# A change to a kernel

A Trainium2 kernel in Tile. Each change is traced through the code before it is run; then its result is given, and at the end why.

## The kernel

This version passes the check below. Parts that the changes do not touch are left out, as marked.

~~~python
from contextlib import ExitStack
import numpy as np
import concourse.bass as bass
import concourse.tile as tile
from concourse import mybir
from concourse._compat import with_exitstack
F32 = mybir.dt.float32
FPR = mybir.dt.float32r
BF16 = mybir.dt.bfloat16
I32 = mybir.dt.int32
AF = mybir.ActivationFunctionType
ALU = mybir.AluOpType
AX = mybir.AxisListType
P = 128
T = 512
C = 256
NT = T // P
NH = 16
HD = 16
LAT = 32
INNER = 512
ND = INNER // P
NS = 16
DTR = 64
FF = 704
HF = FF // 2
NEG = -1.0e30
_PRE = "L0_attn_a_", "L0_attn_b_", "L0_ffn_"
def shape_constants():
# ... lines 30 to 33 left out
    cos = np.tile(cos.T, (4, 1))
    sin = np.tile(sin.T, (4, 1))
# ... lines 36 to 39 left out
    lo = np.where(p[None, :] < p[:, None], NEG, 0.0).astype(np.float32)
# ... lines 41 to 52 left out
def tile_hybrid(ctx: ExitStack, tc: tile.TileContext, w: dict, consts: bass.AP, out: bass.AP):
    nc = tc.nc
    V, S, G, PE = nc.vector, nc.scalar, nc.gpsimd, nc.tensor
    x_in = w["x"]
    B = x_in.shape[0]
    _, offs = shape_constants()
    cp = ctx.enter_context(tc.tile_pool(name="cp", bufs=1))
    wk = ctx.enter_context(tc.tile_pool(name="wk", bufs=2))
    ps = ctx.enter_context(tc.tile_pool(name="ps", bufs=4, space=bass.MemoryType.PSUM))
    dr = ctx.enter_context(tc.tile_pool(name="dr", bufs=2, space=bass.MemoryType.DRAM))
    cnt = [0]
    TB = 5
    TC = 6
    NH4 = 3
    NKS = 1
    def const(shape, dt, tag):
        return cp.tile(shape, dt, tag=tag, name=tag)
    def work(shape, dt, tag, bufs=2):
        cnt[0] += 1
        return wk.tile(shape, dt, tag=tag, name=f"{tag}_{cnt[0]}", bufs=bufs)
    BANKS = {"pa": 2, "pb": 3, "pp": 1, "y0": 1, "y1": 1}
    def psum(tag="pb"):
        cnt[0] += 1
        return ps.tile([P, 512], F32, tag=tag, name=f"{tag}_{cnt[0]}", bufs=BANKS[tag])
    def mm(o, L, R, start=True, stop=True, **kw):
        if isinstance(L, tuple):
            PE.matmul(o, L[0], R[0], start=start, stop=False, **kw)
            PE.matmul(o, L[0], R[1], start=False, stop=False, **kw)
            PE.matmul(o, L[1], R[0], start=False, stop=stop, **kw)
        else:
            PE.matmul(o, L, R, start=start, stop=stop, **kw)
    nkeep = offs["up"][0]
# ... lines 85 to 88 left out
    def cview(n):
        o, k = offs[n]
        return cst[:, o : o + k]
# ... lines 92 to 94 left out
    idb = const([P, P], BF16, "idb")
    upb = const([P, P], BF16, "upb")
# ... lines 97 to 104 left out
    def transpose(o, i, n=None):
        k = i.shape[0]
        PE.transpose(o, i, ident[:k, :k])
    def split_rows(dst, row, n):
        hl = work([1, 2, 512], FPR, "h", NH4)
        S.copy(hl[:, 0, :n], row)
        V.tensor_tensor(hl[:, 1, :n], row, hl[:, 0, :n].bitcast(F32), ALU.subtract)
        nc.sync.dma_start(dst[0:1, :n].bitcast(F32), hl[:, 0, :n].bitcast(F32))
        nc.sync.dma_start(dst[1:2, :n].bitcast(F32), hl[:, 1, :n].bitcast(F32))
    wv = [const([P, 2, 256], FPR, f"wv{i}") for i in range(2)]
    wcp = const([P, 2, 256], F32, "wcp")
    bf2 = const([2, C], FPR, "bf2")
    bcol = const([P, 4, 4], F32, "bcol")
    wqk_d = dr.tile([4, 4, P, 2, 2, P], F32, tag="wqkd", name="wqk_d", bufs=1)
    win_d = dr.tile([8, P, 2, P], F32, tag="wind", name="win_d", bufs=1)
    wqkT = const([P, P], F32, "wqkT")
    wqkb = const([P, 1], F32, "wqkb")
    VW = HD + 1
    vs = const([P, NT, NH * VW + 16], F32, "vs")
    G.memset(vs, 1.0)
    ksts = [const([98, 4, T], FPR, f"kst{i}") for i in range(NKS)]
    for kst in ksts:
        V.tensor_copy(kst[96:98, :, :], ones[96:98, 0:1, None].to_broadcast([2, 4, T]))
    def prep_attention():
        caw = work([P, 6, C], F32, "u", 2)
# ... lines 130 to 146 left out
        nc.sync.dma_start(l2r, w["l2o_w"].rearrange("d l -> l d"), allow_slow_non_contiguous=True)
        k2n = work([LAT, HD], F32, "k2n", 1)
        nc.sync.dma_start(k2n, w["kv2l_w"])
        k2b = work([LAT, 1], F32, "k2b", 1)
        nc.sync.dma_start(k2b, w["kv2l_b"].rearrange("(d o) -> d o", o=1), allow_slow_non_contiguous=True)
        lbc = work([P, 2], F32, "lbc", 1)
        for h in range(4):
            s = slice(h * LAT, (h + 1) * LAT)
            nc.sync.dma_start(lbc[s, 0:1], w["q2l_b"].rearrange("(d o) -> d o", o=1), allow_slow_non_contiguous=True)
            nc.sync.dma_start(lbc[s, 1:2], w["kv2l_b"].rearrange("(d o) -> d o", o=1), allow_slow_non_contiguous=True)
        cpb = work([1, C], F32, "tmp", TB)
        nc.sync.dma_start(cpb, w["cproj_b"].rearrange("(o d) -> o d", o=1))
        isq = float(np.float32(LAT) ** np.float32(-0.5))
        V.tensor_scalar(wqkb, wqkb, isq, None, ALU.mult)
        V.tensor_scalar(wqr, wqr, isq, None, ALU.mult)
        def blockdiag(dst, src, mask, n, k):
            V.tensor_tensor(
                dst.rearrange("p (h k) -> p h k", h=n),
                src[:, None, :].to_broadcast([P, n, k]),
                mask[:, :, None].to_broadcast([P, n, k]),
                ALU.mult,
            )
# ... lines 169 to 175 left out
        V.tensor_copy(k2e.rearrange("p (h k) -> p h k", h=8), k2n[:, None, :].to_broadcast([LAT, 8, HD]))
        V.tensor_copy(l2e.rearrange("p (h k) -> p h k", h=8), l2r[:, None, :].to_broadcast([LAT, 8, HD]))
        pm = psum()
        PE.matmul(pm[:, :HD], k2e, l2r, start=True, stop=True)
        msb = work([P, HD], F32, "msb", 1)
        V.tensor_copy(msb, pm[:, :HD])
        bdm = work([P, P], F32, "hff", 2)
        blockdiag(bdm, msb, m8, 8, HD)
        for half in range(2):
            for q, (bd, base) in enumerate(((bdq, 0), (bdk, 2))):
                st = [work([P, 2, 2, 2, P], FPR, "h", NH4) for _ in range(2)]
                for ct in range(2):
                    o = psum()
                    PE.matmul(o[:, :256], caw[:, base + half, ct * P : (ct + 1) * P], bd, start=True, stop=True)
                    og = o[:, :256].rearrange("p (g l) -> p g l", g=2)
                    oe = og.rearrange("p g (l two) -> p g l two", two=2)
                    wr = work([P, 2, P], F32, "tmp", TB)
                    we = wr.rearrange("p g (l two) -> p g l two", two=2)
                    V.tensor_scalar(we[:, :, :, 0], oe[:, :, :, 1], -1.0, None, ALU.mult)
                    V.tensor_copy(we[:, :, :, 1], oe[:, :, :, 0])
                    for r, src in ((0, og), (1, wr)):
                        S.copy(st[r][:, :, 0, ct, :], src)
                        V.tensor_tensor(st[r][:, :, 1, ct, :], src, st[r][:, :, 0, ct, :].bitcast(F32), ALU.subtract)
                for r in range(2):
                    for g in range(2):
                        nc.sync.dma_start(wqk_d[2 * q + r, half * 2 + g], st[r][:, g].bitcast(F32))
            for ct in range(2):
                o = psum()
                PE.matmul(o[:, :P], caw[:, 4 + half, ct * P : (ct + 1) * P], bdm, start=True, stop=True)
                hs = slice(half * P, (half + 1) * P)
                S.copy(wv[0][:, ct, hs], o[:, :P])
                V.tensor_tensor(wv[1][:, ct, hs], o[:, :P], wv[0][:, ct, hs].bitcast(F32), ALU.subtract)
        for q, (bd, base) in enumerate(((bdq, 0), (bdk, 2))):
            for g in range(4):
                o = psum()
                PE.matmul(o[:, 0:1], bd[:, (g % 2) * P : (g % 2 + 1) * P], cab[:, base + g // 2 : base + g // 2 + 1],
                          start=True, stop=True)
                V.tensor_tensor(bcol[:, 2 * q, g : g + 1], o[:, 0:1], lbc[:, q : q + 1], ALU.add)
            o = psum()
            PE.matmul(o[:, 0:4], rot, bcol[:, 2 * q, :], start=True, stop=True)
            V.tensor_copy(bcol[:, 2 * q + 1, :], o[:, 0:4])
        cpw = work([P, 2, C], F32, "tmp", TB)
        nc.sync.dma_start(cpw, w["cproj_w"].rearrange("(a p) c -> p a c", p=P))
        for ct in range(2):
# ... lines 220 to 228 left out
        for half in range(2):
# ... lines 230 to 233 left out
        for half in range(2):
# ... lines 235 to 237 left out
        split_rows(bf2, row[:, :C], C)
    def newton_rsqrt(dst, v, n, th):
        q = work([P, n], F32, "nrq" + th, 2)
        V.tensor_scalar(dst.bitcast(I32), v.bitcast(I32), -0.5, 1597463007.0, ALU.mult, ALU.add)
        for _ in range(3):
            V.tensor_tensor(q, dst, dst, ALU.mult)
            V.tensor_tensor(q, q, v, ALU.mult)
            V.tensor_scalar(q, q, -0.5, 1.5, ALU.mult, ALU.add)
            V.tensor_tensor(dst, dst, q, ALU.mult)
    def layernorm(dst, src, th=""):
        st = work([P, NT, 6], F32, "lnst" + th, 2)
        mv = work([P, NT, 2], F32, "lnmv" + th, 2)
        for i in range(NT):
            V.bn_stats(st[:, i, :], src[:, i, :])
        for i in range(NT):
            V.bn_aggr(mv[:, i, :], st[:, i, :])
        ve = work([P, NT], F32, "lnve" + th, 2)
        r = work([P, NT], F32, "lnr" + th, 2)
        V.tensor_scalar(ve, mv[:, :, 1], 1e-5, None, ALU.add)
        newton_rsqrt(r, ve, NT, th)
        nm = work([P, NT], F32, "lnnm" + th, 2)
        V.tensor_tensor(nm, mv[:, :, 0], r, ALU.mult)
        V.tensor_scalar(nm, nm, -1.0, None, ALU.mult)
        for i in range(NT):
            S.activation(dst[:, i, :], src[:, i, :], AF.Identity, bias=nm[:, i : i + 1], scale=r[:, i : i + 1])
    def token_transpose(dst, src, lo=None, tag="pb"):
        for ct in range(2):
            o = psum(tag)
            for i in range(NT):
                transpose(o[:, i * P : (i + 1) * P], src[:, i, ct * P : (ct + 1) * P])
            S.copy(dst[:, ct, :], o)
            if lo is not None:
                V.tensor_tensor(lo[:, ct, :], o, dst[:, ct, :].bitcast(F32), ALU.subtract)
    def attention(b, scr):
        xn = work([P, NT, C], F32, "xn", 1)
        nc.sync.dma_start(xn, x_in[b].rearrange("(a p) c -> p a c", p=P))
        layernorm(xn, xn)
        yield
        xT = [work([P, 2, T], FPR, "xT", 1), work([P, 2, T], FPR, "xTl", 1)]
        token_transpose(xT[0], xn, xT[1], "pa")
        for i in range(NT):
            o = psum("pa")
            ti = slice(i * P, (i + 1) * P)
            for ct in range(2):
                mm(o[:, :C], (xT[0][:, ct, ti], xT[1][:, ct, ti]), (wv[0][:, ct, :], wv[1][:, ct, :]), start=(ct == 0), stop=(ct == 1))
            S.copy(vs[:, i, : NH * VW].rearrange("p (h d) -> p h d", h=NH)[:, :, :HD],
                   o[:, :C].rearrange("p (h d) -> p h d", h=NH))
        y = work([P, NT, NH, HD], F32, "xn", 1)
        yield
        for g in range(4):
            yield from attention_group(b, g, xT, y)
        for i in range(NT):
            yf = y[:, i].rearrange("p h d -> p (h d)")
            o = psum("pa")
            for ct in range(2):
                transpose(o[:, ct * P : (ct + 1) * P], yf[:, ct * P : (ct + 1) * P])
            yT = work([P, 2, P], F32, "yT", 2)
            S.copy(yT.rearrange("p a t -> p (a t)"), o[:, :C])
            o = psum("pa")
            for ct in range(2):
                mm(o[:, :C], yT[:, ct, :], wcp[:, ct, :], start=(ct == 0), stop=False)
            PE.matmul(o[:, :C], onesr, bf2[:, :C], start=False, stop=True)
            xr = work([P, C], F32, "yT", 2)
            nc.sync.dma_start(xr, x_in[b, i * P : (i + 1) * P, :])
            V.tensor_tensor(xr, o[:, :C], xr, ALU.add)
            nc.sync.dma_start(scr["x1"][i * P : (i + 1) * P, :], xr)
            yield
    def roped(xT, g, q):
        ts_ = []
        for r, tab in ((0, cos_t), (1, sin_t)):
            wp = work([P, 2, 2, P], FPR, "wp", 2)
            nc.sync.dma_start(wp.bitcast(F32), wqk_d[2 * q + r, g])
            o = psum("pa")
            for ct in range(2):
                mm(o, (wp[:, 0, ct, :], wp[:, 1, ct, :]), (xT[0][:, ct, :], xT[1][:, ct, :]), start=(ct == 0), stop=(ct == 1))
            t = work([P, T], F32, "tmp", TB)
            V.scalar_tensor_tensor(t, o, bcol[:, 2 * q + r, g : g + 1], tab, ALU.add, ALU.mult)
            ts_.append(t)
        G.tensor_tensor(ts_[0], ts_[0], ts_[1], ALU.add)
        return ts_[0]
    def stack(dst, hl, order, g):
        cnt[0] += 1
        d = dr.tile([4, LAT, 2, T], F32, tag="hld", name=f"hld_{cnt[0]}", bufs=4)
        nc.sync.dma_start(d.rearrange("h l a t -> (h l) a t"), hl.bitcast(F32))
        for r, k in enumerate(order):
            nc.sync.dma_start(dst[r * LAT : (r + 1) * LAT, :, :].bitcast(F32), d[:, :, k, :].rearrange("h l t -> l h t"))
    def attention_group(b, g, xT, y):
        k = roped(xT, g, 1)
        kst = ksts[g % NKS]
        qst = work([98, 4, T], FPR, "qst", NKS)
        hl = work([P, 2, T], FPR, "hl", 1)
        S.copy(hl[:, 0, :], k)
        G.tensor_tensor(hl[:, 1, :], k, hl[:, 0, :].bitcast(F32), ALU.subtract)
        stack(kst, hl, (0, 0, 1), g)
        yield
        q = roped(xT, g, 0)
        o = psum("pa")
        PE.matmul(o, wqkT, q, start=True, stop=True)
        hl = work([P, 2, T], FPR, "hl", 1)
        S.activation(hl[:, 0, :], o, AF.Identity, bias=wqkb[:, 0:1])
        V.scalar_tensor_tensor(hl[:, 1, :], o, wqkb[:, 0:1], hl[:, 0, :].bitcast(F32), ALU.add, ALU.subtract)
        stack(qst, hl, (0, 1, 0), g)
        yield
        M = work([P, 4, NT], F32, "mx", 2)
        def scores(o, j, qt):
            n = (qt + 1) * P
            PE.matmul(o[:, :n], qst[:96, j, qt * P : (qt + 1) * P], kst[:96, j, :n], start=True, stop=False)
            PE.matmul(o[:, qt * P : n], idb, upb, start=False, stop=True)
            V.tensor_reduce(M[:, j, qt : qt + 1], o[:, :n], AX.X, ALU.max, negate=True)
        for j in range(4):
            for qt in range(NT - 1, -1, -1):
                scores(psum("pa"), j, qt)
            yield
        o = psum("pa")
        transpose(o[:16, :P], M.rearrange("p a h -> p (a h)"))
        mhl = work([16, 2, P], FPR, "yT", 2)
        S.copy(mhl[:, 0, :], o[:16, :P])
        V.tensor_tensor(mhl[:, 1, :], o[:16, :P], mhl[:, 0, :].bitcast(F32), ALU.subtract)
        cnt[0] += 1
        md = dr.tile([2, 4, NT, P], F32, tag="md", name=f"md_{cnt[0]}", bufs=4)
        nc.sync.dma_start(md.rearrange("a h q p -> (h q) a p"), mhl.bitcast(F32))
        nc.sync.dma_start(qst[96:98, :, :].bitcast(F32), md.rearrange("a h q p -> a h (q p)"))
        yield
        po = psum("pa")
        for kt in range(NT):
            pts = []
            n = (NT - kt) * P
            for j in range(4):
                o = psum("pa")
                PE.matmul(o[:, :n], kst[:, j, kt * P : (kt + 1) * P], qst[:, j, kt * P :], start=True, stop=False)
                PE.matmul(o[:, :P], idb, lob, start=False, stop=True)
                pt = work([P, T], F32, "pt", 4)
                S.activation(pt[:, :n], o[:, :n], AF.Exp)
                pts.append(pt)
            for j in range(4):
                h = g * 4 + j
                PE.matmul(
                    po[j * 32 : (j + 1) * 32, kt * P :], vs[:, kt, h * VW : h * VW + 32], pts[j][:, :n],
                    start=(kt == 0), stop=(kt == NT - 1), tile_position=(0, j * 32),
                )
            yield
        osb = work([P, T], F32, "tmp", TB)
        S.copy(osb, po)
        o = psum("pa")
        for i in range(NT):
            transpose(o[:, i * P : (i + 1) * P], osb[:, i * P : (i + 1) * P])
        o4 = o.rearrange("p (i h d) -> p i h d", i=NT, h=4)
        rd = work([P, NT, 4, 1], F32, "rd", 2)
        V.reciprocal(rd, o4[:, :, :, HD : HD + 1])
        V.tensor_tensor(y[:, :, g * 4 : (g + 1) * 4, :], o4[:, :, :, :HD], rd.to_broadcast([P, NT, 4, HD]), ALU.mult)
    def fp4(dst, src, n, tag, twice=False, pp=P):
        nb = n // 16
        eng = G
        mx = work([P, FF // 16], F32, "qmx", 2)[:pp, :nb]
        s3 = src.rearrange("p (b k) -> p b k", k=16)
        V.tensor_reduce(mx, s3, AX.X, ALU.max, apply_absolute_value=True)
        ns = work([P, FF // 16], F32, "qns", 2)[:pp, :nb]
        V.tensor_scalar(ns, mx, -1.0 / 6.0, -2e-12 if twice else -1e-12, ALU.mult, ALU.min)
        rs = work([P, FF // 16], F32, "qrs", 2)[:pp, :nb]
        V.reciprocal(rs, ns)
        V.tensor_scalar(rs, rs, 1.0 - 2.0**-23, None, ALU.mult)
        v = work([P, FF], F32, "qv", 2)[:pp, :n]
        a = work([P, FF], F32, "qa", 1)[:pp, :n]
        eng.tensor_tensor(v.rearrange("p (b k) -> p b k", k=16), s3, rs[:, :, None].to_broadcast([pp, nb, 16]), ALU.mult)
        V.tensor_scalar(a.bitcast(I32), v.bitcast(I32), 0x7F800000, None, ALU.bitwise_and)
        V.tensor_scalar(a, a, 1.0, 1.5 * 2.0**22, ALU.max, ALU.mult)
        V.tensor_tensor(v, a, v, ALU.add)
        V.tensor_tensor(v, v, a, ALU.subtract)
        eng.tensor_tensor(dst.rearrange("p (b k) -> p b k", k=16), v.rearrange("p (b k) -> p b k", k=16),
                          ns[:, :, None].to_broadcast([pp, nb, 16]), ALU.mult)
    wgu = const([P, 2, 2, FF], F32, "wgu")
    wdn = const([P, 6, C], F32, "wdn")
    def prep_ffn():
        for k, nm in enumerate(("w_gate", "w_up")):
            for hb in range(2):
                st = work([88, 2, 2, C], F32, "h", NH4)
                nc.sync.dma_start(
                    st.rearrange("p a e c -> p (a e) c"),
                    w[nm][hb * HF : (hb + 1) * HF, :].rearrange("(a p) c -> p a c", p=88),
                )
                for a in range(2):
                    sa = st[:, a].rearrange("p e c -> p (e c)")
                    fp4(sa, sa, 2 * C, "qw", pp=88)
                q = st.rearrange("p a e c -> p (a e c)")
                for ct in range(2):
                    o = psum()
                    for a in range(4):
                        transpose(o[:, a * 88 : (a + 1) * 88], q[:, a * C + ct * P : a * C + (ct + 1) * P])
                    S.copy(wgu[:, ct, k, hb * HF : (hb + 1) * HF], o[:, :HF])
        for a in range(2):
            q = work([P, FF], F32, "hff", 2)
            nc.sync.dma_start(q, w["w_down"][a * P : (a + 1) * P, :])
            fp4(q, q, FF, "qw")
            for half in range(2):
                o = psum()
                for k in range(3):
                    kt = half * 3 + k
                    n = min(P, FF - kt * P)
                    transpose(o[:n, k * P : (k + 1) * P], q[:, kt * P : kt * P + n])
                for k in range(3):
                    kt = half * 3 + k
                    n = min(P, FF - kt * P)
                    S.copy(wdn[:n, kt, a * P : (a + 1) * P], o[:n, k * P : (k + 1) * P])
    def ffn(src, dst):
        xn = work([P, NT, C], F32, "fxn", 1)
        nc.sync.dma_start(xn, src.rearrange("(a p) c -> p a c", p=P))
        layernorm(xn, xn, "f")
        yield
        for i in range(0, NT, 2):
            sl = xn[:, i : i + 2, :].rearrange("p a c -> p (a c)")
            fp4(sl, sl, 2 * C, "qx")
            yield
        xT = work([P, 2, T], F32, "fxT", 1)
        token_transpose(xT, xn)
        hs_ = {}
        for i in range(NT + 1):
            if i < NT:
                h = hs_[i] = work([P, FF], F32, "hff", 2)
                ti = slice(i * P, (i + 1) * P)
                for half in range(2):
                    hs = slice(half * HF, (half + 1) * HF)
                    og, ou = psum(), psum()
                    for k, o in ((0, og), (1, ou)):
                        for ct in range(2):
                            mm(o[:, :HF], xT[:, ct, ti], wgu[:, ct, k, hs], start=(ct == 0), stop=(ct == 1))
                    S.activation(h[:, hs], og[:, :HF], AF.Tanh, scale=0.5)
                    V.scalar_tensor_tensor(h[:, hs], h[:, hs], 1.0, og[:, :HF], ALU.add, ALU.mult)
                    V.tensor_tensor(h[:, hs], h[:, hs], ou[:, :HF], ALU.mult)
                    yield
                fp4(h, h, FF, "qh", twice=True)
                yield
            if i == 0:
                continue
            i -= 1
            q = hs_.pop(i)
            hT = work([P, 6, P], F32, "hT", 1)
            for lo_, hi_ in ((0, 4), (4, 6)):
                o = psum()
                for kt in range(lo_, hi_):
                    n = min(P, FF - kt * P)
                    transpose(o[:n, (kt - lo_) * P : (kt - lo_ + 1) * P], q[:, kt * P : kt * P + n])
                if lo_ == 0:
                    S.copy(hT[:, 0:4, :].rearrange("p a t -> p (a t)"), o)
                else:
                    S.copy(hT[:, 4, :], o[:, :P])
                    S.copy(hT[:64, 5, :], o[:64, P : 2 * P])
            xr = work([P, C], F32, "xrf", 2)
            nc.sync.dma_start(xr, src[i * P : (i + 1) * P, :])
            o = psum()
            for kt in range(6):
                n = min(P, FF - kt * P)
                mm(o[:, :C], hT[:n, kt, :], wdn[:n, kt, :], start=(kt == 0), stop=(kt == 5))
            V.scalar_tensor_tensor(xr, o[:, :C], 0.5, xr, ALU.mult, ALU.add)
            nc.sync.dma_start(dst[i * P : (i + 1) * P, :], xr)
            yield
    bin_ = const([P, 8], F32, "bin")
    binh = const([P, 8], F32, "binh")
    wout_d = dr.tile([P, ND, C], F32, tag="woutd", name="wout_d", bufs=1)
    wxp_d = dr.tile([2, P, ND, 96], F32, tag="wxpd", name="wxp_d", bufs=1)
# ... lines 497 to 500 left out
    NA = 2
    TH = T // 2
# ... lines 503 to 509 left out
    G.memset(dbt, 1.0)
    def prep_mamba():
        gb = work([P, 2, 2], F32, "gb", 1)
        nc.sync.dma_start(gb[:, 0, :], w["gamma"].rearrange("(a p) -> p a", p=P), allow_slow_non_contiguous=True)
        nc.sync.dma_start(gb[:, 1, :], w["beta"].rearrange("(a p) -> p a", p=P), allow_slow_non_contiguous=True)
        o = psum()
        win = work([P, 2, 2 * INNER], F32, "dt", 2)
        nc.sync.dma_start(win, w["in_w"].rearrange("(a p) n -> p a n", p=P))
        for m in range(8):
            for ct in range(2):
                PE.matmul(o[:, m : m + 1], win[:, ct, m * P : (m + 1) * P], gb[:, 1, ct : ct + 1],
                          start=(ct == 0), stop=(ct == 1))
        V.tensor_copy(bin_, o[:, :8])
        V.tensor_scalar(binh, bin_, 0.5, None, ALU.mult)
        for ct in range(2):
            V.tensor_scalar(win[:, ct, :], win[:, ct, :], gb[:, 0, ct : ct + 1], None, ALU.mult)
        nc.sync.dma_start(win_d.rearrange("m p a n -> p a m n"), win.rearrange("p a (m n) -> p a m n", m=8))
        wout = work([P, ND, C], F32, "h", NH4)
        nc.sync.dma_start(wout, w["out_w"].rearrange("(a p) n -> p a n", p=P))
        V.tensor_scalar(wout, wout, 0.5, None, ALU.mult)
        nc.sync.dma_start(wout_d, wout)
        for d, sx in enumerate(("", "_b")):
            wxp = work([P, ND, 96], F32, "tmpA", 3)
            nc.sync.dma_start(wxp, w["xproj_w" + sx].rearrange("(a p) n -> p a n", p=P))
            V.tensor_scalar(wxp, wxp, 0.5, None, ALU.mult)
            V.tensor_scalar(wxp[:, :, DTR : DTR + NS], wxp[:, :, DTR : DTR + NS], 0.5, None, ALU.mult)
            nc.sync.dma_start(wxp_d[d], wxp)
            nc.sync.dma_start(Aneg[:, d], w["A_log" + sx].rearrange("(a p) n -> p a n", p=P))
            nc.sync.dma_start(Dh[:, d, :], w["D_skip" + sx].rearrange("(a p) -> p a", p=P), allow_slow_non_contiguous=True)
            nc.sync.dma_start(cw[:, d], w["conv_w" + sx].rearrange("(a p) k -> p a k", p=P))
            nc.sync.dma_start(cb[:, d, :], w["conv_b" + sx].rearrange("(a p) -> p a", p=P), allow_slow_non_contiguous=True)
        S.activation(Aneg, Aneg, AF.Exp)
        V.tensor_scalar(Aneg, Aneg, -1.0, None, ALU.mult)
        V.tensor_scalar(Dh, Dh, 0.5, None, ALU.mult)
    def conv(d, m, xs, dst):
        def tap(k):
            o = k if d == 0 else 6 - k
            return xs[:, o : o + T]
        acc = work([P, T], F32, "tmpB", TC)
        S.activation(acc, tap(3), AF.Identity, bias=cb[:, d, m : m + 1], scale=cw[:, d, m, 3:4])
        for k in range(3):
            V.scalar_tensor_tensor(acc, tap(k), cw[:, d, m, k : k + 1], acc, ALU.mult, ALU.add)
        S.activation(dst, acc, AF.Tanh, scale=0.5)
        V.scalar_tensor_tensor(dst, dst, 1.0, acc, ALU.add, ALU.mult)
    def mamba_pre(src, scr):
        xn = work([P, NT, C], F32, "fxn", 1)
        nc.sync.dma_start(xn, src.rearrange("(a p) c -> p a c", p=P))
        layernorm(xn, xn, "f")
        for i in range(NT):
            xr = work([P, C], F32, "xrf", 2)
            nc.sync.dma_start(xr, src[i * P : (i + 1) * P, :])
            G.tensor_tensor(xr, xr, xn[:, i, :], ALU.add)
            nc.sync.dma_start(scr["x3"][i * P : (i + 1) * P, :], xr)
        yield
        layernorm(xn, xn, "f")
        xT = work([P, 2, T], F32, "fxT", 1)
        token_transpose(xT, xn)
        yield
        for m in range(8):
            wp = work([P, 2, P], F32, "xrf", 2)
            nc.sync.dma_start(wp, win_d[m])
            o = psum()
            for ct in range(2):
                mm(o, wp[:, ct, :], xT[:, ct, :], start=(ct == 0), stop=(ct == 1))
            if m < ND:
                xs = xsb[m % 2]
                S.activation(xs[:, 3 : 3 + T], o, AF.Identity, bias=bin_[:, m : m + 1])
                yield
                for d in range(2):
                    xb = work([P, T], F32, "tmpB", TC)
                    conv(d, m, xs, xb)
                    nc.sync.dma_start(scr["xc"][4 * d + m], xb)
                    yield
            else:
                th = work([P, T], F32, "tmpB", TC)
                S.activation(th, o, AF.Tanh, bias=binh[:, m : m + 1], scale=0.5)
                zb = work([P, T], F32, "tmpB", TC)
                S.activation(zb, o, AF.Identity, bias=bin_[:, m : m + 1])
                V.scalar_tensor_tensor(zb, th, 1.0, zb, ALU.add, ALU.mult)
                nc.sync.dma_start(scr["sz"][m - ND], zb)
                yield
    def merge(scr):
        gt = []
        for mp in range(2):
            mg = [psum() for _ in range(2)]
            for kt in range(8):
                wp = work([P, 2 * P], F32, "tmpB", TC)
                nc.sync.dma_start(wp, w["merge_w"][kt * P : (kt + 1) * P, mp * 2 * P : (mp + 1) * 2 * P])
                yp = work([P, T], F32, "tmpB", TC)
                nc.sync.dma_start(yp, scr["y"][kt])
                for e in range(2):
                    mm(mg[e], wp[:, e * P : (e + 1) * P], yp, start=(kt == 0), stop=(kt == 7))
            for e in range(2):
                sz = work([P, T], F32, "tmpB", TC)
                nc.sync.dma_start(sz, scr["sz"][2 * mp + e])
                V.tensor_tensor(sz, mg[e], sz, ALU.mult)
                gt.append(sz)
            yield
        wout = work([P, ND, C], F32, "fxT", 1)
        nc.sync.dma_start(wout, wout_d)
        for i in range(NT):
            o = psum()
            xr = work([P, C], F32, "xrf", 2)
            nc.sync.dma_start(xr, scr["x3"][i * P : (i + 1) * P, :])
            for kt in range(ND):
                mm(o[:, :C], gt[kt][:, i * P : (i + 1) * P], wout[:, kt, :], start=(kt == 0), stop=(kt == ND - 1))
            V.tensor_tensor(xr, o[:, :C], xr, ALU.add)
            nc.sync.dma_start(scr["x4"][i * P : (i + 1) * P, :], xr)
            yield
    def ssm_prep(b, d, scr):
        u = work([P, ND, T], F32, "u", 2)
        nc.sync.dma_start(u, scr["xc"][4 * d : 4 * d + 4].rearrange("m p t -> p m t"))
        sx = ("", "_b")[d]
        wxp = work([P, ND, 96], F32, "tmpA", 3)
        nc.sync.dma_start(wxp, wxp_d[d])
        wdt = work([DTR + 1, INNER], F32, "tmpA", 3)
        nc.sync.dma_start(wdt[:DTR, :], w["dt_w" + sx])
        nc.sync.dma_start(wdt[DTR : DTR + 1, :], w["dt_b" + sx].rearrange("(o n) -> o n", o=1))
        o = psum("pp")
        for m in range(ND):
            mm(o[:96, :], wxp[:, m, :], u[:, m, :], start=(m == 0), stop=(m == ND - 1))
        S.copy(dbt[:DTR, :], o[:DTR, :])
        bc = work([32, T], F32, "tmpA", 3)
        S.copy(bc, o[DTR:96, :])
        bcd = dr.tile([NS, 2, T], F32, tag="bcd", name=f"bcd_{b}_{d}", bufs=3)
        nc.sync.dma_start(bcd.rearrange("n k t -> k n t"), bc)
        dt = work([P, ND, T], F32, "dt", 2)
        prep[(b, d)] = dt, u, bcd
        for m in range(ND):
            o = psum("pp")
            PE.matmul(o, wdt[:, m * P : (m + 1) * P], dbt, start=True, stop=True)
            ex = work([P, T], F32, "tmpA", 3)
            lg = work([P, T], F32, "tmpA", 3)
            S.activation(dt[:, m, :], o, AF.Relu)
            S.activation(ex, o, AF.Abs)
            S.activation(ex, ex, AF.Exp, scale=-1.0)
            S.activation(lg, ex, AF.Ln, bias=1.0)
            G.tensor_tensor(dt[:, m, :], dt[:, m, :], lg, ALU.add)
            V.tensor_scalar(lg, ex, 1.0, -1.0, ALU.add, ALU.add)
            G.tensor_tensor(ex, ex, lg, ALU.subtract)
            V.tensor_tensor(dt[:, m, :], dt[:, m, :], ex, ALU.add)
            G.tensor_tensor(u[:, m, :], dt[:, m, :], u[:, m, :], ALU.mult)
            yield
    def ssm(b, d, scr):
        dt, u, bcd = prep[(b, d)]
        lo, z = (1, 0) if d == 0 else (0, TH)
# ... lines 656 to 703 left out
    def scratch(b):
        def d(n, shape):
            return dr.tile(shape, F32, tag="s" + n, name=f"s{n}_{b}", bufs=5)
        return {"x1": d("x1", [T, C]), "x2": d("x2", [T, C]), "x3": d("x3", [T, C]), "x4": d("x4", [T, C]),
                "xc": d("xc", [8, P, T]), "sz": d("sz", [4, P, T]), "y": d("y", [8, P, T])}
    def thread_a(b):
        if b < B:
            scrs[b] = scratch(b)
            yield from attention(b, scrs[b])
    def thread_b(done, new):
        if 0 <= done < B:
            yield from merge(scrs[done])
            yield from ffn(scrs[done]["x4"], out[done])
        if new < B:
            if new == 0:
                prep_ffn()
            yield from ffn(scrs[new]["x1"], scrs[new]["x2"])
            if new == 0:
                prep_mamba()
            yield from mamba_pre(scrs[new]["x2"], scrs[new])
    def interleave(*gens):
        runs = []
        for n, g in gens:
            runs.append([0.0, n, g])
        tot = max(n for n, _ in gens)
        for r in range(tot):
            for run in runs:
                run[0] += run[1] / tot
                while run[0] >= 1.0 - 1e-9:
                    run[0] -= 1.0
                    next(run[2], None)
            yield
        for run in runs:
            for _ in run[2]:
                yield
    def thread_s(b):
        for d in range(2):
            nb, nd = (b, 1) if d == 0 else (b + 1, 0)
            nxt = ssm_prep(nb, nd, scrs[nb]) if nb < B else iter(())
            for k, _ in enumerate(ssm(b, d, scrs[b])):
                if k >= PREP_AT and k % 2 == 0:
                    next(nxt, None)
                yield
            for _ in nxt:
                pass
    NA_, NB_, NS_ = 54, 110, 64
    PREP_AT = 14
    prep = {}
    prep_attention()
    scrs = {}
    for _ in thread_a(0):
        pass
    for _ in interleave((NA_, thread_a(1)), (NB_ // 2, thread_b(-1, 0))):
        pass
    for _ in ssm_prep(0, 0, scrs[0]):
        pass
    for _ in interleave((NA_, thread_a(2)), (NB_ // 2, thread_b(-1, 1))):
        pass
    for b in range(B):
        for _ in interleave((NS_, thread_s(b)), (NA_, thread_a(b + 3)), (NB_, thread_b(b - 1, b + 2))):
            pass
    for _ in thread_b(B - 1, B):
        pass
_A = ["x", "c_attn_w", "c_attn_b", "q2l_w", "q2l_b", "kv2l_w", "kv2l_b", "l2o_w", "l2o_b", "wqk_w", "wqk_b", "cproj_w", "cproj_b"]
_M = ["gamma", "beta", "in_w", "conv_w", "conv_b", "xproj_w", "dt_w", "dt_b", "A_log", "D_skip", "conv_w_b", "conv_b_b",
      "xproj_w_b", "dt_w_b", "dt_b_b", "A_log_b", "D_skip_b", "merge_w", "out_w"]
_F = ["w_gate", "w_up", "w_down"]
_INS = [("L0_attn_a_" + n, n) for n in _A] + [("L0_attn_b_" + n, n) for n in _M] + [("L0_ffn_" + n, n) for n in _F]
def kernel(**inputs):
# ... lines 773 to 779 left out
    for full, short in _INS:
        a = _np.ascontiguousarray(inputs[full])
        arrays[f"in_{short}"] = a
        args[short] = nc.dram_tensor(f"in_{short}", a.shape, _mybir.dt.from_np(a.dtype), kind="ExternalInput").ap()
    ct, _ = shape_constants()
    arrays["consts"] = ct
    cst = nc.dram_tensor("consts", ct.shape, _mybir.dt.from_np(ct.dtype), kind="ExternalInput").ap()
    shape = arrays["in_x"].shape
    out = nc.dram_tensor("out_0", shape, _mybir.dt.from_np(_np.dtype("float32")), kind="ExternalOutput").ap()
# ... lines 789 to 793 left out
~~~

## The check

Each version is built for the chip and then run in the instruction-level simulator with its race detector on. The run must end, and the outputs must be finite and agree with the reference within bounds. A version can fail by a data race, a semaphore race, a deadlock, NaN or inf, wrong values, a read of memory that it has not written, or a refusal by the build. The simulator fills memory that was never written with NaN and refuses most reads of bytes that still belong to an earlier tile. Tile gives a tile its slot at its first write; tiles of one tag take their slots in the order in which the code first writes them, while other ready work may be reordered; a deadlock over slots is found when the kernel is built.

## Change 1, to the kernel above

~~~diff
--- before.py
+++ after.py
@@ -1,3 +1,4 @@
+import itertools
 from contextlib import ExitStack
 import numpy as np
 import concourse.bass as bass
@@ -63,6 +64,7 @@
     cnt = [0]
     TB = 5
     TC = 6
+    XB = 4
     NH4 = 3
     NKS = 1
     def const(shape, dt, tag):
@@ -70,7 +72,7 @@
     def work(shape, dt, tag, bufs=2):
         cnt[0] += 1
         return wk.tile(shape, dt, tag=tag, name=f"{tag}_{cnt[0]}", bufs=bufs)
-    BANKS = {"pa": 2, "pb": 3, "pp": 1, "y0": 1, "y1": 1}
+    BANKS = {"pa": 1, "po": 1, "pb": 3, "pp": 1, "y0": 1, "y1": 1}
     def psum(tag="pb"):
         cnt[0] += 1
         return ps.tile([P, 512], F32, tag=tag, name=f"{tag}_{cnt[0]}", bufs=BANKS[tag])
@@ -111,11 +113,11 @@
         V.tensor_tensor(hl[:, 1, :n], row, hl[:, 0, :n].bitcast(F32), ALU.subtract)
         nc.sync.dma_start(dst[0:1, :n].bitcast(F32), hl[:, 0, :n].bitcast(F32))
         nc.sync.dma_start(dst[1:2, :n].bitcast(F32), hl[:, 1, :n].bitcast(F32))
-    wv = [const([P, 2, 256], FPR, f"wv{i}") for i in range(2)]
+    wv = const([P, 2, 256], F32, "wv")
     wcp = const([P, 2, 256], F32, "wcp")
     bf2 = const([2, C], FPR, "bf2")
     bcol = const([P, 4, 4], F32, "bcol")
-    wqk_d = dr.tile([4, 4, P, 2, 2, P], F32, tag="wqkd", name="wqk_d", bufs=1)
+    wqk_d = dr.tile([2, 4, P, 2, 2, P], F32, tag="wqkd", name="wqk_d", bufs=1)
     win_d = dr.tile([8, P, 2, P], F32, tag="wind", name="win_d", bufs=1)
     wqkT = const([P, P], F32, "wqkT")
     wqkb = const([P, 1], F32, "wqkb")
@@ -183,28 +185,22 @@
         blockdiag(bdm, msb, m8, 8, HD)
         for half in range(2):
             for q, (bd, base) in enumerate(((bdq, 0), (bdk, 2))):
-                st = [work([P, 2, 2, 2, P], FPR, "h", NH4) for _ in range(2)]
+                st = work([P, 2, 2, 2, P], F32, "h", NH4)
                 for ct in range(2):
                     o = psum()
                     PE.matmul(o[:, :256], caw[:, base + half, ct * P : (ct + 1) * P], bd, start=True, stop=True)
                     og = o[:, :256].rearrange("p (g l) -> p g l", g=2)
                     oe = og.rearrange("p g (l two) -> p g l two", two=2)
-                    wr = work([P, 2, P], F32, "tmp", TB)
-                    we = wr.rearrange("p g (l two) -> p g l two", two=2)
+                    we = st[:, :, 1, ct, :].rearrange("p g (l two) -> p g l two", two=2)
+                    S.copy(st[:, :, 0, ct, :], og)
                     V.tensor_scalar(we[:, :, :, 0], oe[:, :, :, 1], -1.0, None, ALU.mult)
                     V.tensor_copy(we[:, :, :, 1], oe[:, :, :, 0])
-                    for r, src in ((0, og), (1, wr)):
-                        S.copy(st[r][:, :, 0, ct, :], src)
-                        V.tensor_tensor(st[r][:, :, 1, ct, :], src, st[r][:, :, 0, ct, :].bitcast(F32), ALU.subtract)
-                for r in range(2):
-                    for g in range(2):
-                        nc.sync.dma_start(wqk_d[2 * q + r, half * 2 + g], st[r][:, g].bitcast(F32))
+                for g in range(2):
+                    nc.sync.dma_start(wqk_d[q, half * 2 + g], st[:, g])
             for ct in range(2):
                 o = psum()
                 PE.matmul(o[:, :P], caw[:, 4 + half, ct * P : (ct + 1) * P], bdm, start=True, stop=True)
-                hs = slice(half * P, (half + 1) * P)
-                S.copy(wv[0][:, ct, hs], o[:, :P])
-                V.tensor_tensor(wv[1][:, ct, hs], o[:, :P], wv[0][:, ct, hs].bitcast(F32), ALU.subtract)
+                S.copy(wv[:, ct, half * P : (half + 1) * P], o[:, :P])
         for q, (bd, base) in enumerate(((bdq, 0), (bdk, 2))):
             for g in range(4):
                 o = psum()
@@ -260,32 +256,45 @@
         V.tensor_scalar(nm, nm, -1.0, None, ALU.mult)
         for i in range(NT):
             S.activation(dst[:, i, :], src[:, i, :], AF.Identity, bias=nm[:, i : i + 1], scale=r[:, i : i + 1])
-    def token_transpose(dst, src, lo=None, tag="pb"):
+    def token_transpose(dst, src, tag="pb"):
         for ct in range(2):
             o = psum(tag)
             for i in range(NT):
                 transpose(o[:, i * P : (i + 1) * P], src[:, i, ct * P : (ct + 1) * P])
             S.copy(dst[:, ct, :], o)
-            if lo is not None:
-                V.tensor_tensor(lo[:, ct, :], o, dst[:, ct, :].bitcast(F32), ALU.subtract)
     def attention(b, scr):
         xn = work([P, NT, C], F32, "xn", 1)
         nc.sync.dma_start(xn, x_in[b].rearrange("(a p) c -> p a c", p=P))
         layernorm(xn, xn)
         yield
-        xT = [work([P, 2, T], FPR, "xT", 1), work([P, 2, T], FPR, "xTl", 1)]
-        token_transpose(xT[0], xn, xT[1], "pa")
+        xT = work([P, 2, T], F32, "xT", 1)
+        token_transpose(xT, xn, "pa")
+        yield
+        lat = yield from latents(xT, 0)
         for i in range(NT):
             o = psum("pa")
-            ti = slice(i * P, (i + 1) * P)
             for ct in range(2):
-                mm(o[:, :C], (xT[0][:, ct, ti], xT[1][:, ct, ti]), (wv[0][:, ct, :], wv[1][:, ct, :]), start=(ct == 0), stop=(ct == 1))
+                mm(o[:, :C], xT[:, ct, i * P : (i + 1) * P], wv[:, ct, :], start=(ct == 0), stop=(ct == 1))
             S.copy(vs[:, i, : NH * VW].rearrange("p (h d) -> p h d", h=NH)[:, :, :HD],
                    o[:, :C].rearrange("p (h d) -> p h d", h=NH))
         y = work([P, NT, NH, HD], F32, "xn", 1)
         yield
         for g in range(4):
-            yield from attention_group(b, g, xT, y)
+            ahead = latents(xT, g + 1) if g < 3 else iter(())
+            nxt = None
+            for k, _ in enumerate(heads(g, lat, y)):
+                if k % 2 == 0:
+                    try:
+                        next(ahead)
+                    except StopIteration as e:
+                        nxt = e.value or nxt
+                yield
+            while nxt is None and g < 3:
+                try:
+                    next(ahead)
+                except StopIteration as e:
+                    nxt = e.value
+            lat = nxt
         for i in range(NT):
             yf = y[:, i].rearrange("p h d -> p (h d)")
             o = psum("pa")
@@ -303,50 +312,58 @@
             nc.sync.dma_start(scr["x1"][i * P : (i + 1) * P, :], xr)
             yield
     def roped(xT, g, q):
+        wp = work([P, 2, 2, P], F32, "wp", 2)
+        nc.sync.dma_start(wp, wqk_d[q, g])
         ts_ = []
         for r, tab in ((0, cos_t), (1, sin_t)):
-            wp = work([P, 2, 2, P], FPR, "wp", 2)
-            nc.sync.dma_start(wp.bitcast(F32), wqk_d[2 * q + r, g])
-            o = psum("pa")
+            o = psum("pp")
             for ct in range(2):
-                mm(o, (wp[:, 0, ct, :], wp[:, 1, ct, :]), (xT[0][:, ct, :], xT[1][:, ct, :]), start=(ct == 0), stop=(ct == 1))
+                mm(o, wp[:, r, ct, :], xT[:, ct, :], start=(ct == 0), stop=(ct == 1))
             t = work([P, T], F32, "tmp", TB)
             V.scalar_tensor_tensor(t, o, bcol[:, 2 * q + r, g : g + 1], tab, ALU.add, ALU.mult)
             ts_.append(t)
         G.tensor_tensor(ts_[0], ts_[0], ts_[1], ALU.add)
         return ts_[0]
-    def stack(dst, hl, order, g):
+    def spill(hl):
         cnt[0] += 1
-        d = dr.tile([4, LAT, 2, T], F32, tag="hld", name=f"hld_{cnt[0]}", bufs=4)
+        d = dr.tile([4, LAT, 2, T], F32, tag="hld", name=f"hld_{cnt[0]}", bufs=6)
         nc.sync.dma_start(d.rearrange("h l a t -> (h l) a t"), hl.bitcast(F32))
+        return d
+    def stack(dst, d, order):
         for r, k in enumerate(order):
             nc.sync.dma_start(dst[r * LAT : (r + 1) * LAT, :, :].bitcast(F32), d[:, :, k, :].rearrange("h l t -> l h t"))
-    def attention_group(b, g, xT, y):
+    def latents(xT, g):
         k = roped(xT, g, 1)
-        kst = ksts[g % NKS]
-        qst = work([98, 4, T], FPR, "qst", NKS)
+        yield
         hl = work([P, 2, T], FPR, "hl", 1)
         S.copy(hl[:, 0, :], k)
         G.tensor_tensor(hl[:, 1, :], k, hl[:, 0, :].bitcast(F32), ALU.subtract)
-        stack(kst, hl, (0, 0, 1), g)
+        kd = spill(hl)
         yield
         q = roped(xT, g, 0)
-        o = psum("pa")
+        yield
+        o = psum("pp")
         PE.matmul(o, wqkT, q, start=True, stop=True)
         hl = work([P, 2, T], FPR, "hl", 1)
         S.activation(hl[:, 0, :], o, AF.Identity, bias=wqkb[:, 0:1])
         V.scalar_tensor_tensor(hl[:, 1, :], o, wqkb[:, 0:1], hl[:, 0, :].bitcast(F32), ALU.add, ALU.subtract)
-        stack(qst, hl, (0, 1, 0), g)
+        qd = spill(hl)
+        yield
+        return kd, qd
+    def heads(g, lat, y):
+        kst = ksts[g % NKS]
+        qst = work([98, 4, T], FPR, "qst", NKS)
+        stack(kst, lat[0], (0, 0, 1))
+        stack(qst, lat[1], (0, 1, 0))
         yield
         M = work([P, 4, NT], F32, "mx", 2)
-        def scores(o, j, qt):
-            n = (qt + 1) * P
-            PE.matmul(o[:, :n], qst[:96, j, qt * P : (qt + 1) * P], kst[:96, j, :n], start=True, stop=False)
-            PE.matmul(o[:, qt * P : n], idb, upb, start=False, stop=True)
-            V.tensor_reduce(M[:, j, qt : qt + 1], o[:, :n], AX.X, ALU.max, negate=True)
         for j in range(4):
             for qt in range(NT - 1, -1, -1):
-                scores(psum("pa"), j, qt)
+                o = psum("pa")
+                n = (qt + 1) * P
+                PE.matmul(o[:, :n], qst[:96, j, qt * P : (qt + 1) * P], kst[:96, j, :n], start=True, stop=False)
+                PE.matmul(o[:, qt * P : n], idb, upb, start=False, stop=True)
+                V.tensor_reduce(M[:, j, qt : qt + 1], o[:, :n], AX.X, ALU.max, negate=True)
             yield
         o = psum("pa")
         transpose(o[:16, :P], M.rearrange("p a h -> p (a h)"))
@@ -358,7 +375,7 @@
         nc.sync.dma_start(md.rearrange("a h q p -> (h q) a p"), mhl.bitcast(F32))
         nc.sync.dma_start(qst[96:98, :, :].bitcast(F32), md.rearrange("a h q p -> a h (q p)"))
         yield
-        po = psum("pa")
+        po = psum("po")
         for kt in range(NT):
             pts = []
             n = (NT - kt) * P
@@ -378,13 +395,14 @@
             yield
         osb = work([P, T], F32, "tmp", TB)
         S.copy(osb, po)
-        o = psum("pa")
+        o = psum("po")
         for i in range(NT):
             transpose(o[:, i * P : (i + 1) * P], osb[:, i * P : (i + 1) * P])
         o4 = o.rearrange("p (i h d) -> p i h d", i=NT, h=4)
         rd = work([P, NT, 4, 1], F32, "rd", 2)
         V.reciprocal(rd, o4[:, :, :, HD : HD + 1])
         V.tensor_tensor(y[:, :, g * 4 : (g + 1) * 4, :], o4[:, :, :, :HD], rd.to_broadcast([P, NT, 4, HD]), ALU.mult)
+        yield
     def fp4(dst, src, n, tag, twice=False, pp=P):
         nb = n // 16
         eng = G
@@ -447,7 +465,7 @@
             sl = xn[:, i : i + 2, :].rearrange("p a c -> p (a c)")
             fp4(sl, sl, 2 * C, "qx")
             yield
-        xT = work([P, 2, T], F32, "fxT", 1)
+        xT = work([P, 2, T], F32, "fxT", 2)
         token_transpose(xT, xn)
         hs_ = {}
         for i in range(NT + 1):
@@ -481,7 +499,7 @@
                 else:
                     S.copy(hT[:, 4, :], o[:, :P])
                     S.copy(hT[:64, 5, :], o[:64, P : 2 * P])
-            xr = work([P, C], F32, "xrf", 2)
+            xr = work([P, C], F32, "xrf", XB)
             nc.sync.dma_start(xr, src[i * P : (i + 1) * P, :])
             o = psum()
             for kt in range(6):
@@ -556,17 +574,17 @@
         nc.sync.dma_start(xn, src.rearrange("(a p) c -> p a c", p=P))
         layernorm(xn, xn, "f")
         for i in range(NT):
-            xr = work([P, C], F32, "xrf", 2)
+            xr = work([P, C], F32, "xrf", XB)
             nc.sync.dma_start(xr, src[i * P : (i + 1) * P, :])
             G.tensor_tensor(xr, xr, xn[:, i, :], ALU.add)
             nc.sync.dma_start(scr["x3"][i * P : (i + 1) * P, :], xr)
         yield
         layernorm(xn, xn, "f")
-        xT = work([P, 2, T], F32, "fxT", 1)
+        xT = work([P, 2, T], F32, "fxT", 2)
         token_transpose(xT, xn)
         yield
         for m in range(8):
-            wp = work([P, 2, P], F32, "xrf", 2)
+            wp = work([P, 2, P], F32, "xrf", XB)
             nc.sync.dma_start(wp, win_d[m])
             o = psum()
             for ct in range(2):
@@ -589,33 +607,40 @@
                 nc.sync.dma_start(scr["sz"][m - ND], zb)
                 yield
     def merge(scr):
-        gt = []
-        for mp in range(2):
-            mg = [psum() for _ in range(2)]
-            for kt in range(8):
-                wp = work([P, 2 * P], F32, "tmpB", TC)
-                nc.sync.dma_start(wp, w["merge_w"][kt * P : (kt + 1) * P, mp * 2 * P : (mp + 1) * 2 * P])
-                yp = work([P, T], F32, "tmpB", TC)
-                nc.sync.dma_start(yp, scr["y"][kt])
-                for e in range(2):
-                    mm(mg[e], wp[:, e * P : (e + 1) * P], yp, start=(kt == 0), stop=(kt == 7))
-            for e in range(2):
-                sz = work([P, T], F32, "tmpB", TC)
-                nc.sync.dma_start(sz, scr["sz"][2 * mp + e])
-                V.tensor_tensor(sz, mg[e], sz, ALU.mult)
+        for th in range(2):
+            tr = slice(th * TH, (th + 1) * TH)
+            gt = []
+            for mp in range(2):
+                mg = psum()
+                for k2 in range(0, 8, 2):
+                    wp = work([P, 2, 2 * P], F32, "tmpB", TC)
+                    nc.sync.dma_start(wp, w["merge_w"][k2 * P : (k2 + 2) * P, mp * 2 * P : (mp + 1) * 2 * P].rearrange("(a p) n -> p a n", p=P))
+                    yp = work([P, 2, TH], F32, "tmpB", TC)
+                    nc.sync.dma_start(yp, scr["y"][k2 : k2 + 2, :, tr].rearrange("m p t -> p m t"))
+                    for a in range(2):
+                        for e in range(2):
+                            mm(mg[:, e * TH : (e + 1) * TH], wp[:, a, e * P : (e + 1) * P], yp[:, a, :],
+                               start=(k2 + a == 0 and e == 0), stop=(k2 + a == 7))
+                    yield
+                sz = work([P, 2, TH], F32, "tmpB", TC)
+                nc.sync.dma_start(sz, scr["sz"][2 * mp : 2 * mp + 2, :, tr].rearrange("m p t -> p m t"))
+                V.tensor_tensor(sz.rearrange("p m t -> p (m t)"), mg, sz.rearrange("p m t -> p (m t)"), ALU.mult)
                 gt.append(sz)
-            yield
-        wout = work([P, ND, C], F32, "fxT", 1)
-        nc.sync.dma_start(wout, wout_d)
-        for i in range(NT):
-            o = psum()
-            xr = work([P, C], F32, "xrf", 2)
-            nc.sync.dma_start(xr, scr["x3"][i * P : (i + 1) * P, :])
-            for kt in range(ND):
-                mm(o[:, :C], gt[kt][:, i * P : (i + 1) * P], wout[:, kt, :], start=(kt == 0), stop=(kt == ND - 1))
-            V.tensor_tensor(xr, o[:, :C], xr, ALU.add)
-            nc.sync.dma_start(scr["x4"][i * P : (i + 1) * P, :], xr)
-            yield
+            wo = []
+            for a in range(2):
+                wo.append(work([P, 2, C], F32, "tmpB", TC))
+                nc.sync.dma_start(wo[a], wout_d[:, 2 * a : 2 * a + 2, :])
+            for i in range(2):
+                o = psum()
+                xr = work([P, C], F32, "xrf", XB)
+                rows = slice((2 * th + i) * P, (2 * th + i + 1) * P)
+                nc.sync.dma_start(xr, scr["x3"][rows, :])
+                for kt in range(ND):
+                    mm(o[:, :C], gt[kt // 2][:, kt % 2, i * P : (i + 1) * P], wo[kt // 2][:, kt % 2, :],
+                       start=(kt == 0), stop=(kt == ND - 1))
+                V.tensor_tensor(xr, o[:, :C], xr, ALU.add)
+                nc.sync.dma_start(scr["x4"][rows, :], xr)
+                yield
     def ssm_prep(b, d, scr):
         u = work([P, ND, T], F32, "u", 2)
         nc.sync.dma_start(u, scr["xc"][4 * d : 4 * d + 4].rearrange("m p t -> p m t"))
@@ -710,17 +735,21 @@
         if b < B:
             scrs[b] = scratch(b)
             yield from attention(b, scrs[b])
+    def both(*gens):
+        gens = list(gens)
+        while gens:
+            for g in list(gens):
+                try:
+                    next(g)
+                except StopIteration:
+                    gens.remove(g)
+                else:
+                    yield
     def thread_b(done, new):
-        if 0 <= done < B:
-            yield from merge(scrs[done])
-            yield from ffn(scrs[done]["x4"], out[done])
-        if new < B:
-            if new == 0:
-                prep_ffn()
-            yield from ffn(scrs[new]["x1"], scrs[new]["x2"])
-            if new == 0:
-                prep_mamba()
-            yield from mamba_pre(scrs[new]["x2"], scrs[new])
+        d, n = 0 <= done < B, new < B
+        yield from both(*([merge(scrs[done])] if d else []), *([ffn(scrs[new]["x1"], scrs[new]["x2"])] if n else []))
+        yield from both(*([ffn(scrs[done]["x4"], out[done])] if d else []),
+                        *([mamba_pre(scrs[new]["x2"], scrs[new])] if n else []))
     def interleave(*gens):
         runs = []
         for n, g in gens:
@@ -746,10 +775,12 @@
                 yield
             for _ in nxt:
                 pass
-    NA_, NB_, NS_ = 54, 110, 64
+    NA_, NB_, NS_ = 64, 90, 64
     PREP_AT = 14
     prep = {}
     prep_attention()
+    prep_ffn()
+    prep_mamba()
     scrs = {}
     for _ in thread_a(0):
         pass
@@ -757,10 +788,12 @@
         pass
     for _ in ssm_prep(0, 0, scrs[0]):
         pass
-    for _ in interleave((NA_, thread_a(2)), (NB_ // 2, thread_b(-1, 1))):
+    first = thread_s(0)
+    for _ in interleave((NS_ // 2, itertools.islice(first, NS_ // 2)), (NA_, thread_a(2)), (NB_ // 2, thread_b(-1, 1))):
         pass
     for b in range(B):
-        for _ in interleave((NS_, thread_s(b)), (NA_, thread_a(b + 3)), (NB_, thread_b(b - 1, b + 2))):
+        s_ = (NS_ // 2, first) if b == 0 else (NS_, thread_s(b))
+        for _ in interleave(s_, (NA_, thread_a(b + 3)), (NB_, thread_b(b - 1, b + 2))):
             pass
     for _ in thread_b(B - 1, B):
         pass
~~~

### Trace

1. Hunks in order.
 - `itertools` is imported and `XB = 4` added. `BANKS` becomes pa 1, po 1, pb 3, pp 1, y0 1, y1 1.
 - `wv` becomes one F32 const. `wqk_d` becomes `[2, 4, P, 2, 2, P]`.
 - `prep_attention`: one F32 `st` per q holds the plain and rotated weights. `wv` is a single copy.
 - `token_transpose` loses `lo`.
 - `attention` uses a single F32 `xT`, with `latents` run ahead of `heads`.
 - `roped` uses tag pp and one `wp`. `stack` is split into `spill` (hld, bufs 6) and `stack`. `po` moves to its own tag.
 - `fxT` goes from 1 to 2 bufs and `xrf` from 2 to 4.
 - `merge` works in token halves with `[P, 2, TH]` tiles in tmpB.
 - `both` alternates two generators. `thread_b` pairs merge(done) with ffn(new), then ffn(done) with mamba_pre(new).
 - `prep_ffn` and `prep_mamba` move up front. Half of `thread_s(0)` starts early through `islice`.

2. Does space grow? PSUM: 1+1+3+1+1+1 = 8 banks, the count that the Trainium skill's PSUM page gives. SBUF per partition: wv −2048, xTl −4096, fxT +4096, xrf +2·1024 = +2048. The net is 0. The new tmpB tiles are 2·256·4 = 2048 bytes, as large as `[P, T]`.

3. Weights. `st` is indexed p, g, r, ct, l. `st[:, g]` is `[P, 2, 2, P]`, the shape of `wqk_d[q, g]` and of `wp`. `we` writes −o[2l+1] to column 2l and o[2l] to column 2l+1, as `wr` did. `wp[:, r, ct, :]` pairs with `bcol[:, 2 * q + r, ...]`. Layout agrees. `wv` is written for both ct and both halves before `attention` reads it. Uses of `wv` in the omitted lines 220-237 cannot be seen.

4. Does `lat` ever become None for g = 1..3? `heads` yields 1 + 4 + 1 + 4 + 1 = 11 times, so `next(ahead)` runs at k = 0, 2, 4, 6, 8, 10. `latents` yields four times, and the fifth call, at k = 8, raises StopIteration carrying `(kd, qd)`. At k = 10 the value is None, and `e.value or nxt` keeps the pair. For g = 3, `iter(())` raises and the while loop is skipped. Four hld tiles at most are live, against 6.

5. One-bank tags in attention. `pa` in the scores: two matmuls, then the reduce. In the kt loop: two matmuls, then Exp. Nothing in `pa` stays live across another `pa`, since the accumulator sits in `po`. The second `psum("po")` waits for `S.copy(osb, po)`, which does not depend on it. `pp` is shared by `roped`, `latents` and `ssm_prep`, and each use is read out before its generator yields. `tmp` holds two rope tiles at most plus `osb`, out of 5. No cycle here.

6. `merge` accumulation. `mg` holds e=0 in columns 0-255 and e=1 in 256-511. Only k2+a=0, e=0 has start. That clears the bank's bits, so the first e=1 matmul overwrites, and later ones add. This is the idiom the Trainium skill's PSUM page allows: the first flag on the first matmul only, with disjoint columns. tmpB has at most two sz and two wo held out of 6, leaving slots for the next wp and yp.

7. `both(merge(done), ffn(new))`: `mg` holds one pb bank over four yields, and ffn needs og and ou, or a single o. 1+2 = 3 banks. `fxn` is used by ffn alone, and merge no longer uses fxT. A pb tile of ffn never needs something that merge holds without being able to finish it. This pairing closes.

8. `both(ffn(done), mamba_pre(new))`. Both begin with `xn = work([P, NT, C], F32, "fxn", 1)`. The diff raised fxT and xrf but left fxn at one slot. Is the shared slot only a delay, or a cycle? Round by round:
 - Round 1: ffn writes xnF by `dma_start(xn, ...)`, runs layernorm and yields. mamba_pre then writes xnM by its DMA, which needs the only fxn slot, still xnF's. Its layernorm, its x3 loop and its yield follow in the code.
 - Round 2: ffn runs `fp4(sl, sl, ...)` for i = 0. mamba_pre runs its second layernorm and `token_transpose(xT, xn)`. The latter first writes pb tiles oM0 and oM1 by PE transposes that read xnM.
 - Round 3: ffn runs fp4 for i = 2. mamba_pre runs m = 0, with another pb tile.
 - Round 4: ffn runs its own `token_transpose(xT, xn)`, which first writes pb tiles oF0 and oF1 from xnF. These are the last reads of xnF.

9. Can reordering rescue it? The fp4 steps of rounds 2 and 3 may overtake mamba_pre's blocked instructions, because qmx, qns, qrs, qv and qa belong to ffn only. The transposes of round 4 cannot. They write tag pb, and tiles of one tag are first written in code order, so oF0 comes after oM0. Then oM0 waits for xnM's data, xnM waits for the fxn slot, the slot waits for xnF's last read (the transposes into oF0 and oF1), and oF0 waits behind oM0. That is a closed ring. Three pb banks do not help, as the order of first writes binds, not the count. fxT has the same inversion: mamba_pre's xT precedes ffn's, so its second slot does not break the ring either.

10. Is the pairing reached? `thread_b(b - 1, b + 2)` has both halves active for b ≥ 1 and b + 2 < B, so from B = 4 on, first at b = 1 with done 0 and new 3. B is `x_in.shape[0]` and is not printed. Lookahead to `thread_a(b + 3)` and DRAM scratch with `bufs=5` fit a batch of at least 4. In the old `thread_b` the generators ran one after another, so fxn never had two owners with interleaved code.

11. Remaining places. `prep_ffn` and `prep_mamba` read only inputs and consts already defined. `islice(first, 32)` takes 32 steps of `thread_s(0)`. `ssm_prep(1, 0)` starts only at k ≥ 14 of the second direction, so early reading of `scrs[1]["xc"]` would require ssm to yield about 18 times or fewer per direction. Its yields are in omitted lines, and `NS_ = 64` suggests 32.

12. Weighing: values, banks and space hold in the printed code. The ring over fxn and pb follows from the code's order on every schedule once B ≥ 4, and it would be met while the kernel is built, before any simulation. The forecast is a slot deadlock; what stays uncertain is the unseen batch size.

Verdict before the run: it deadlocks (chance of passing: 8 in 100).

### Result

The version deadlocked.

~~~text
DeadlockException: Deadlock detected!
Tile fxn_2398_9575 (needed by I-9576, InstDMACopy from kernel.py::574) is waiting for a slot of tag 'fxn' of pool 'wk' (bufs=1); all of that tag's slots are held by fxn_2386_9510.
Tile xrf_2449_9815 (needed by I-9816, InstDMACopy from kernel.py::588) is waiting for a slot of tag 'xrf' of pool 'wk' (bufs=4); all of that tag's slots are held by xrf_2405_9611, xrf_2406_9615, xrf_2407_9619, xrf_2408_9623.
Tile h_3468_14468 (needed by I-14469, InstTensorCopy from kernel.py::701) is waiting for a slot of tag 'h' of pool 'wk' (bufs=3); all of that tag's slots are held by h_3420_14274, h_3438_14348, h_3452_14402.
Tile wp_3612_15269 (needed by I-15270, InstDMACopy from kernel.py::316) is waiting for a slot of tag 'wp' of pool 'wk' (bufs=2); all of that tag's slots are held by wp_3561_15030, wp_3580_15117.
Tile rep_3501_14626 (needed by I-14627, InstDMACopy from kernel.py::689) is waiting for a slot of tag 'rep' of pool 'wk' (bufs=2); all of that tag's slots are held by rep_3451_14396, rep_3478_14517.
If the tiles on a line above must be live at the same time, raise bufs= for their tag or give some of them another tag.
  line 822, in kernel: with _tile.TileContext(nc) as tc:
~~~

## Trying a fix

Steps 8 and 9 found it: `fxn_2398_9575`, needed at line 574, is `mamba_pre`'s `xn`; `fxn_2386_9510` is `ffn`'s, holding the one slot. `ffn` must pass `token_transpose` before `mamba_pre` starts. Staggering supplies that order without the 4096 bytes of a second slot.

~~~diff
--- before.py
+++ after.py
@@ -749,6 +749,7 @@
         d, n = 0 <= done < B, new < B
         yield from both(*([merge(scrs[done])] if d else []), *([ffn(scrs[new]["x1"], scrs[new]["x2"])] if n else []))
-        yield from both(*([ffn(scrs[done]["x4"], out[done])] if d else []),
-                        *([mamba_pre(scrs[new]["x2"], scrs[new])] if n else []))
+        late = ffn(scrs[done]["x4"], out[done]) if d else iter(())
+        yield from itertools.islice(late, 4)
+        yield from both(late, *([mamba_pre(scrs[new]["x2"], scrs[new])] if n else []))
     def interleave(*gens):
         runs = []
~~~

Four yields carry `ffn` past `layernorm`, both `fp4` calls, `token_transpose` and the first half, so every read of its `fxn` tile precedes `mamba_pre`'s first write in code. The `pb` order then agrees with the slot order. `fxT` holds two tiles against two slots, and `xrf` carries none across a yield. No space is added. Left-out lines of `ssm` might hide a second ring or a race, but the printed tags close. Chance of passing: 86 in 100.

The patched version stopped with an error in the simulator.

~~~text
RuntimeError: I-8096: start=False matmul into pb_2012_7843 outside an open accumulation group in that PSUM bank (none started, already stopped, or the data belongs to another group): missing start=True?
~~~

### A second try, on top of the first

The build now ends, so the ring over `fxn` is gone and a fault that it hid shows in the simulator. I-8096 is a `start=False` matmul into `pb_2012_7843`. The only printed `pb` bank shared by interleaved column halves is `mg` in `merge`. There `start` comes once, with e=0, but `stop=(k2 + a == 7)` comes twice: on matmul 15 of 16, e=0, and on matmul 16, e=1. The first stop closes the group, and the last matmul finds it already stopped. The first e=1 matmul lies directly behind the tile's opening, while I-8096 lies some 250 numbers past 7843, which fits the last one. Change 1 set this off by packing both halves into one bank. The repair here stops the group once, on its last matmul. Splitting `mg` would put two `pb` banks beside `og` and `ou`, four against three, so a tile would have to wait for a slot.

~~~diff
--- before.py
+++ after.py
@@ -621,5 +621,5 @@
                         for e in range(2):
                             mm(mg[:, e * TH : (e + 1) * TH], wp[:, a, e * P : (e + 1) * P], yp[:, a, :],
-                               start=(k2 + a == 0 and e == 0), stop=(k2 + a == 7))
+                               start=(k2 + a == 0 and e == 0), stop=(k2 + a == 7 and e == 1))
                     yield
                 sz = work([P, 2, TH], F32, "tmpB", TC)
~~~

One start on matmul 1 and one stop on matmul 16 make the bank a single group. The start clears the bits once, so the first e=1 matmul overwrites and the others add; the values stay as intended, and the read of `mg` follows the stop. No slot or byte changes. What remains is whether the check counts e=0 as closed by the e=1 stop, and later faults in `ssm` or the comparison. Chance of passing: 83 in 100.

The patched version passed the check.

The run confirms both hunks: the first run already built without the ring, and this one ends with values accepted; the patched version was not run on a chip. The stagger cures the fault and gives up the overlap of `ffn(done)`'s first four steps with `mamba_pre`. The stop hunk gives the check one well-formed group; `last_mm` has no observable effect on hardware, so it changes nothing of what the chip adds. That second hunk only quiets the check; the stagger is what removes the deadlock.

## Why change 1 failed

The deciding rule, that tiles of one tag are first written in code order, is the check's stated rule; the alternation in `both` supplies the inversion. The message confirms the `fxn` wait alone, and the `pb` link is inferred from the code. Before the change `thread_b` ran the generators one after another, which protected the single slot.

The second fault has its own rule. On the partitions that a matmul writes, the simulator keeps one accumulation group per PSUM bank, and `stop=True` closes it for every column there. Other 32-partition quadrants of the bank have groups of their own: the four heads in `po` each start and stop in one bank, and that passes. Column halves that share a bank and its partitions, and whose matmuls interleave, therefore share one start and one stop. The Trainium skill's PSUM page measures that `last_mm` leaves the bits set, so this early stop costs no sums on a chip. Before the change each `mg[e]` had its own bank, with its own start and stop.

On a chip. The build stops while the instructions are being ordered, so no program exists and nothing reaches a chip.

The trace in hindsight. Steps 8 and 9 decided it: both generators own `fxn`, and the order of `pb` first writes keeps the first owner alive. The first try's run bears this out, since the build ends once `ffn` is staggered. Step 6 weighed the start flag alone, and its bits hold, but it left out the stop, which the simulator then refused; so step 12's "values, banks and space hold" was too wide for the check. Recounted: 8 PSUM banks; net SBUF −2048 −4096 +4096 +2048 = 0; 11 yields in `heads`; 4 in `latents`; `ffn`'s transposes in round 4. Step 10 left B unseen and guessed at least 4; the deadlock settles that the pairing is reached. Step 11 rested on left-out lines of `ssm`; the pass of the patched version shows no fault there.

To carry over. When generators that ran in sequence are interleaved, list every tag that both use. For each tag whose slots the first owner can fill, check whether that owner's last reader must first write a tile of another shared tag that the code orders behind a tile of the second owner which itself waits for the slot. When two outputs are packed into one PSUM bank, check the stop flag as well as the start flag.
